# Forward pass of a four-layer graph attention network over sixteen graphs

A Trainium2 kernel in raw Bass, and a series of changes to it. Each change is traced through the code, then its result is given.

The kernel runs three attention layers and a final pairwise-scored attention layer over B = 16 graphs of N = 1024 nodes, with layer 3 of graph g interleaved slot by slot with layers 0 to 2 of graph g + 1. TensorE makes scores and products in PSUM. ScalarE and VectorE apply the leaky slope, the exponentials and the norms, and they share the `ring` units of layer 3. Each 128-row tile of probabilities is transposed in 32×32 blocks by `dve.transpose` into `blocks` or `blocks3`, and `move` then rearranges those blocks by DMA into `pairT` or `tile3T`, whose partitions are score columns that meet value rows in a matmul. Every engine has its own instruction stream, and explicit semaphores with running counts order reads and writes, among them `s_blocks`, `s_moved`, `s_pv`, `s_vec` and the turn counters for PSUM places.

## The inputs

The reference program's inputs, by name, type and shape:

~~~text
x: float32 [16, 1024, 64]
adj: int32 [16, 1024, 1024]
L0_gnn_W: float32 [64, 64]
L0_gnn_a: float32 [128]
L1_gnn_W: float32 [64, 64]
L1_gnn_a: float32 [128, 1]
L1_gnn_bias: float32 [1, 64]
L2_gnn_Wq: float32 [64, 512]
L2_gnn_bq: float32 [512]
L2_gnn_Wk: float32 [64, 512]
L2_gnn_bk: float32 [512]
L2_gnn_Wv: float32 [64, 512]
L2_gnn_bv: float32 [512]
L2_gnn_edge_bias: float32 [5, 8]
L2_gnn_Wp: float32 [512, 64]
L2_gnn_bp: float32 [64]
L3_gnn_lin_w: float32 [64, 64]
L3_gnn_lin_b: float32 [64]
L3_gnn_W_w: float32 [64, 128]
L3_gnn_a: float32 [64, 1]
~~~

## The kernel

This version passes the check below. Parts that the changes do not touch are left out, as marked.

~~~python
from contextlib import ExitStack
import concourse.bass as bass
from concourse import mybir
F32 = mybir.dt.float32
F32R = mybir.dt.float32r
BF16 = mybir.dt.bfloat16
I32 = mybir.dt.int32
ALU = mybir.AluOpType
ACT = mybir.ActivationFunctionType
AX = mybir.AxisListType
P = 128
B, N, F = 16, 1024, 64
NT = N // P
H, HP = 8, 4
TYPES = 5
HALF = N // 2
MASKED = -9.0e15
CODE = 2.0 ** -100
ALPHA = (0.2, 0.1, 0.2)
GAIN = tuple((1.0 - a) / a for a in ALPHA)
EPS = 1e-5
TILES_A = 2 * NT
TILES = TILES_A + H * NT
PAIRS = TILES // 2
PAIRS_A = TILES_A // 2
GROUPS = NT * 16
MOVE_DONE = 16 * 16
RING = 3
BASE = (6, 36)
BASE_2 = 66
GAP = 2
ACT_LAG, DVE_LAG = 2, 2
SPLIT = 66
def slot_of(m):
    layer, t = divmod(m, NT)
    if layer < 2:
        return BASE[layer] + t
    n = m - TILES_A
    return BASE_2 + n + GAP * (n // (2 * NT))
def last_of(pair):
    return slot_of(TILES_A + 2 * NT * pair + 2 * NT - 1)
TILE_AT = {slot_of(m): m for m in range(TILES)}
def steps_of_slots():
    steps, s = [], 0
    while len([u for u in steps if u is not None]) < GROUPS:
        m = TILE_AT.get(s, 0)
        skipped = m >= TILES_A and m % 2
        steps.append(None if skipped else len([u for u in steps if u is not None]))
        s += 1
    return steps
STEPS = steps_of_slots()
SLOTS = len(STEPS)
# ... lines 53 to 63 left out
PV_AT = products_at()
MOVE_AT = {slot_of(2 * k + 1) + DVE_LAG + 2: k for k in range(PAIRS)}
Q_AT = {last_of((h - 2) // 2) + 1 + h % 2: h for h in range(2, H)}
VW_AT = {last_of(p) + GAP + 7: p + 1 for p in range(HP - 1)}
END_2 = last_of(HP - 1)
COPY_AT = {slot_of(TILES_A + 2 * NT * p + 8 * c + 7) + 10 + (p == HP - 1 and c): (p, c) for p in range(HP) for c in range(2)}
HEADS_AT = {last_of(p) + 10 + (p == HP - 1): p for p in range(HP)}
XT2_AT, SIDE_AT = END_2 + 19, END_2 + 22
TOP_AT = {20 + 3 * t: t for t in range(NT)}
TOP_ALL_AT = 44
TOP3_AT = {STEPS.index(16 * T) + 1: T for T in range(NT)}
COPY3_AT = {STEPS.index(16 * T + 13) + 2: T for T in range(NT)}
LOAD_X_AT = 50
ADJ_AT = {110: 0, 112: 1, 128: 2, 131: 3, 134: 4, 140: 5, 147: 6, 156: 7}
def of_step(s):
    u = STEPS[s]
    return (None, None) if u is None else divmod(u, 16)
def uses_of(ring, tail, ahead):
    uses = []
    for s in range(SLOTS):
# ... lines 84 to 93 left out
        if ahead:
# ... lines 95 to 124 left out
            if s == SIDE_AT:
                uses += [("v3", 0), ("ucol", 0)]
    return uses
def numbered(uses, before):
    table = {name: n for n, name in enumerate(uses)}
    table.update({("before",) + name: n - len(before) for n, name in enumerate(before)})
    return table
FIRST_USES = uses_of(False, False, True)
BODY0_USES = uses_of(True, False, True)
BODY_USES = uses_of(True, True, True)
LAST_USES = uses_of(True, True, False) + [("pv3", NT), ("out3", 1)]
FIRST = numbered(FIRST_USES, [])
BODY0 = numbered(BODY0_USES, FIRST_USES)
BODY = numbered(BODY_USES, BODY_USES)
LAST = numbered(LAST_USES, BODY_USES)
assert len(BODY_USES) % 2 == 0
for each in (("v3", 0), ("ucol", 0), ("pv3", NT - 2)):
    assert BODY_USES.index(each) - len(BODY_USES) == BODY0_USES.index(each) - len(BODY0_USES)
def by_part(rows):
    return rows.rearrange("p (b c j) -> p c b j", c=4, j=32)
def not_first(a):
    return not isinstance(a, int) or a > 0
ACT_UNIT, DVE_UNIT, PE_STEP = 1.07, 0.69, 1.72
def side_work(s, ahead):
    act = dve = pe = 0.0
    T, kk = of_step(s)
    if kk is not None:
        act += 1.3 if kk == 3 else 0.0
        dve += 1.25 if kk == 5 else 0.0
        pe += {3: 0.8, 13: 1.1}.get(kk, 0.0)
    dve += 1.4 if s in TOP3_AT else 0.0
    act += 0.4 if s in COPY3_AT else 0.0
    act += {3: 1.0, 16: 0.6, 19: 0.7}.get(s, 0.0)
    dve += {4: 1.2, 17: 1.8, 18: 2.0, 19: 0.4, 20: 3.0, 23: 0.8}.get(s, 0.0)
    pe += {1: 1.8, 14: 1.8, 15: 1.1}.get(s, 0.0)
    if not ahead:
        return act, dve, pe
    if s in TILE_AT:
        pe += 1.3 if TILE_AT[s] >= TILES_A else 0.9
    if s in PV_AT:
        pe += 1.1 if PV_AT[s][1] is not None else 1.9
    act += (1.1 if s - ACT_LAG in TILE_AT else 0.0) + (1.3 if s - ACT_LAG - 1 in TILE_AT else 0.0)
    dve += (1.3 if s - DVE_LAG in TILE_AT else 0.0) + (1.25 if s - DVE_LAG - 2 in TILE_AT else 0.0)
    act += {4: 1.0, 5: 0.8}.get(s, 0.0)
    dve += {5: 1.2}.get(s, 0.0)
    pe += {2: 1.8, 3: 1.8}.get(s, 0.0)
    for layer in range(2):
        v = s - BASE[layer]
        act += {13: 0.6, 17: 0.6, 20: 0.6, 26: 1.0 + 2.0 * layer, 28: 1.0, 29: 1.0 - 0.2 * layer, 30: 0.3 * layer,
                31: 1.0 * layer}.get(v, 0.0)
        dve += {19: 3.4, 21: 4.0, 24: 0.8 + 0.8 * layer, 27: 1.2 * layer, 28: 1.2, 29: 1.2 * layer}.get(v, 0.0)
        pe += {17: 1.0, 24: 1.0, 26: 1.8, 27: 1.8, 28: 1.8 * layer, 29: 1.8 * layer}.get(v, 0.0)
    act += (1.0 if s - ACT_LAG in Q_AT else 0.0) + (1.0 if s - 2 in VW_AT else 0.0) + (0.6 if s in COPY_AT else 0.0)
# ... lines 178 to 199 left out
UNITS = {ahead: shared_units(ahead) for ahead in (False, True)}
def act_units(u, ahead):
    return UNITS[ahead][u]
def build(nc, x, xT, adj, W0, W0T, a0T, W1, W1T, a1T, bias1, WqT, bq, WkT, bk, WvT, bv, edge_bias, Wp, bp,
          lin_w, lin_wT, lin_b, W_wT, a3, out):
    with ExitStack() as ctx:
        def sb(name, shape, dt=F32):
            return ctx.enter_context(nc.sbuf_tensor(name, shape, dt))
        def sem(name):
            return ctx.enter_context(nc.semaphore(name))
        psum = ctx.enter_context(nc.psum_tensor("psum", [P, 8, HALF], F32))
        def banks(first):
            return psum[:, first:first + 2, :].rearrange("p a b -> p (a b)")
# ... lines 213 to 263 left out
        WS = sb("WS", [F, 2, F + 1])
        WD = sb("WD", [F, 2, P])
# ... lines 266 to 284 left out
        G = sb("G", [F + 1, 2, 2, F])
# ... lines 286 to 297 left out
        def two_of(first):
            return work[:, first:first + 2, :].rearrange("p a b -> p (a b)")
# ... lines 300 to 362 left out
        SETUP = 19
        FROM_ONE = (s_turn_free[0], s_turn_free[1], s_turned, s_ring_free, s_store)
        ONE = 1
        first = (FIRST, 0, 0)
        body0 = (BODY0, len(FIRST_USES) // 2, len(FIRST_USES) % 2)
        BEFORE_BODY = len(FIRST_USES) + len(BODY0_USES)
        def body(g):
            return (BODY, BEFORE_BODY // 2 + (g - 1) * (len(BODY_USES) // 2), BEFORE_BODY % 2)
        last = (LAST, BEFORE_BODY // 2 + (B - 2) * (len(BODY_USES) // 2), BEFORE_BODY % 2)
        def place(it, name):
            return turns[(it[2] + it[0][name]) % 2]
        def freed(it, name):
            return s_turn_free[(it[2] + it[0][name]) % 2]
        def uses_before(it, name):
            return ONE + it[1] + (it[2] + it[0][name]) // 2
        def fill(eng, it, name):
            eng.wait_ge(freed(it, name), uses_before(it, name))
        def filled(eng, it, name):
            eng.wait_ge(s_turned, ONE + 2 * it[1] + it[2] + it[0][name] + 1)
        def in_sbuf(eng, it, name):
            eng.wait_ge(freed(it, name), uses_before(it, name) + 1)
        block = ctx.enter_context(nc.Block())
        loads = []
        @block.sync
        def _(sp):
            def load(dst, src):
                loads.append(1)
                with nc.allow_non_contiguous_dma(reason="small constants"):
                    sp.dma_start(dst, src).then_inc(s_load, 16)
            def ready(sem_, value):
                if not isinstance(value, int):
                    value = sp.to_reg(value)
                    sp.wait_ge(s_setup, SETUP)
                sp.wait_ge(sem_, value)
            def load_x(a):
                sp.dma_start(x_in[:], x[bass.ds(a, 1)].rearrange("a (t p) f -> p (a t) f", p=P)).then_inc(s_xin, 16)
                sp.dma_start(xT_in, xT[bass.ds(a, 1)].rearrange("a f n -> f (a n)")).then_inc(s_xin, 16)
            def load_adj(a, t):
                sp.dma_start(adj_in[:, t % 2, :],
                             adj[bass.ds(a, 1), t * P:(t + 1) * P, :].rearrange("a p j -> p (a j)")).then_inc(s_adj[t % 2], 16)
            def next_adj(a, t):
                ready(s_adj_free, a * NT + t - 1)
                load_adj(a, t)
            def move(dst, src, done):
                parts = src.rearrange("p (c y) -> p c y", c=4)
                for turn_ in range(4):
                    for i in range(4):
                        c = (i + turn_) % 4
                        sp.dma_start(dst[32 * c:32 * c + 32, i, :], parts[32 * i:32 * i + 32, c, :]).then_inc(done, 16)
            def move_pair(a, k):
                ready(s_blocks, a * TILES + 2 * k + 2)
                if k >= 2:
                    ready(s_pv, a * PAIRS + k - 1)
                elif not_first(a):
                    ready(s_pv, a * PAIRS)
                move(pairT[k % 2].rearrange("p (i y) -> p i y", i=4), blocks[k % 2], s_moved[k % 8])
            def move_tile(g, T, it, used):
                ready(s_blocks3, g * NT + T + 1)
                if used is not None:
                    ready(freed(it, used), uses_before(it, used) + 1)
                move(tile3T.rearrange("p (i y) -> p i y", i=4), blocks3, s_moved3)
            def copy_mask(a, T):
                ready(s_mask_next, a * NT + NT)
                if not_first(a) or T >= 2:
                    ready(s_mask[T % 2], (a * (NT // 2) + T // 2) * 16)
                if not_first(a):
                    ready(s_top3, (a - 1) * NT + T + 1)
                sp.dma_start(mask[:, T, :], mask_next[:, T, :]).then_inc(s_mask[T % 2], 16)
            def store(g):
                ready(s_xn3, g * 2 + 2)
                sp.dma_start(out[bass.ds(g, 1)].rearrange("a (t p) f -> p (a t) f", p=P), yout[:]).then_inc(s_store, 16)
            def ahead(a, s, more):
                if s in MOVE_AT:
                    move_pair(a, MOVE_AT[s])
                if more and s == LOAD_X_AT:
                    ready(s_xin_free, a + 1)
                    load_x(a + 1)
                if more and s in ADJ_AT:
                    next_adj(a + 1, ADJ_AT[s])
# ... lines 442 to 484 left out
            for t in range(2, NT):
                sp.wait_ge(s_adj_free, t - 1)
                load_adj(0, t)
            for T in range(NT):
# ... lines 489 to 497 left out
            store(B - 1)
            sp.wait_ge(s_store, ONE + 16 * B)
        LOADED = 16 * len(loads)
        @block.tensor
        def _(pe):
            def turned(ins):
                ins.then_inc(s_turned, 1)
            pe.wait_ge(s_load, LOADED)
            pe.wait_ge(s_bv_wide, 1)
# ... lines 507 to 520 left out
            def both_ready(it, name, sem_, value):
                free = uses_before(it, name)
                if not isinstance(value, int):
                    free, value = pe.to_reg(free), pe.to_reg(value)
                    pe.wait_ge(s_setup, SETUP)
                pe.wait_ge(freed(it, name), free)
                pe.wait_ge(sem_, value)
            def turn_rows(dst, src, width=P):
                for t in range(NT):
                    mm = pe.transpose(dst[0:width, t * P:(t + 1) * P], src(t), ident[:])
                return mm
            def from_xT(dst, weights, src=xTa):
                for c in range(2):
                    mm = pe.matmul(dst[:, c * HALF:(c + 1) * HALF], weights, src[:, c * HALF:(c + 1) * HALF],
                                   start=True, stop=True)
                return mm
            def G_of(s):
                return G[:, s, :, :].rearrange("p a b -> p (a b)")
            def make_values(dst, src, w):
                for j in range(NT):
                    mm = pe.matmul(dst[:, j * P:j * P + w.shape[1]], src[:, j * P:(j + 1) * P], w, start=True, stop=True)
                return mm
            def column(a, it, layer):
                if layer == 0:
                    pe.wait_ge(s_xin, a * 32 + 32)
                else:
                    in_sbuf(pe, it, ("xTa", 0))
                fill(pe, it, ("column", layer))
                turned(from_xT(place(it, ("column", layer)), WD[:, layer, :], xTa[0:F, :] if layer else xT_in))
            def values_of(it, layer):
                fill(pe, it, ("values", layer))
                turned(make_values(place(it, ("values", layer)), xTa[0:F, :] if layer else xT_in, WS[:, layer, :]))
            def make_q(a, it, h):
                if h == 0:
                    pe.wait_ge(s_xTa, a + 1)
                fill(pe, it, ("q", h))
                for c in range(2):
                    half = slice(c * F, (c + 1) * F)
                    cols = slice(c * HALF, (c + 1) * HALF)
                    mm = pe.matmul(place(it, ("q", h))[:, cols], Aq[half, h, :, :].rearrange("p a b -> p (a b)"),
                                   x_half[c][:, cols], start=True, stop=True)
                turned(mm)
            def make_vw(it, pair):
                fill(pe, it, ("vw", pair))
                for j in range(NT // 2):
                    for k in range(2):
                        half = slice(k * F, (k + 1) * F)
                        rows_ = slice((j + k * NT // 2) * P, (j + k * NT // 2 + 1) * P)
                        mm = pe.matmul(place(it, ("vw", pair))[:, rows_], x_half[k][:, rows_],
                                       Cv[half, 2 * pair:2 * pair + 2, :].rearrange("p a b -> p (a b)"),
                                       start=True, stop=True)
                turned(mm)
# ... lines 573 to 597 left out
            def pair_arrived(a, k):
                pe.wait_ge(s_moved[k % 8], (a * (PAIRS // 8) + k // 8 + 1) * MOVE_DONE)
            def pv_pair(a, it, k):
                layer, p = divmod(k, NT // 2)
# ... lines 602 to 634 left out
            def turn_out_a(a, it, layer):
                fill(pe, it, ("outA", layer))
                pe.wait_ge(s_copied_a, a * 4 + 2 * layer + 2)
                turned(turn_rows(place(it, ("outA", layer)), lambda t: heads_T[:, t * P:(t + 1) * P]))
            def turn_x_a(a, it, layer):
                both_ready(it, ("xTa", layer), s_xn_a, a * 4 + 2 * layer + 2)
                dst = place(it, ("xTa", layer))
                if layer == 0:
                    turned(turn_rows(dst, lambda t: xdup[:, t, 0, :], F))
                else:
                    turned(turn_rows(dst, lambda t: xdup[:, t, :, :].rearrange("p a b -> p (a b)")))
            def make_beta(a):
                pe.wait_ge(s_copied_a, a * 4 + 4)
                for t in range(NT):
                    mm = pe.matmul(outT[:, t * H:(t + 1) * H], xTa[:, t * P:(t + 1) * P], cbeta[:], start=True, stop=True)
                mm.then_inc(s_beta, 1)
            def turn_heads(a, it, pair):
                fill(pe, it, ("heads", pair))
                pe.wait_ge(s_copied, a * 2 * HP + 2 * pair + 2)
                turned(turn_rows(place(it, ("heads", pair)), lambda t: heads_T[:, t * P:(t + 1) * P]))
            def turn_x2(a, it):
                both_ready(it, ("xT2", 0), s_xn2, a * 2 + 2)
                turned(turn_rows(place(it, ("xT2", 0)), lambda t: x2[:, t, :], F))
            def side_products(it):
                in_sbuf(pe, it, ("xT2", 0))
                fill(pe, it, ("v3", 0))
                turned(from_xT(place(it, ("v3", 0)), G_of(1)))
                fill(pe, it, ("ucol", 0))
                turned(from_xT(place(it, ("ucol", 0)), G_of(0)))
# ... lines 664 to 704 left out
            def ring_step(g, u):
# ... lines 706 to 717 left out
                if kk == (3 if T else 12):
                    if T == 0:
                        pe.wait_ge(freed(it3[0], ("column3", 0)), uses_before(it3[0], ("column3", 0)) + 1)
                    for c in range(2):
                        cols = slice(c * HALF, (c + 1) * HALF)
# ... lines 723 to 725 left out
            def column_3(it):
                in_sbuf(pe, it, ("before", "v3", 0))
                fill(pe, it, ("column3", 0))
                turned(from_xT(place(it, ("column3", 0)), lin3[0:F, :], v3[0:F, :]))
            def values_3(it):
                fill(pe, it, ("values3", 0))
                turned(make_values(place(it, ("values3", 0)), xTa[:], linT_s[:, :]))
            def pv_tile(g, T, it, name):
                if T == 0:
                    in_sbuf(pe, it, ("values3", 0))
                fill(pe, it, name)
                pe.wait_ge(s_moved3, (g * NT + T + 1) * MOVE_DONE)
                src = tile3T.rearrange("p (a b i) -> p b a i", a=4, i=32)
                for j in range(NT):
# ... lines 740 to 743 left out
            def turn_out3(it, name, copied):
                fill(pe, it, name)
                in_sbuf(pe, it, copied)
                turned(turn_rows(place(it, name), lambda t: heads3[t // 4][:, t % 4 * P:(t % 4 + 1) * P]))
# ... lines 748 to 767 left out
            layer3(0, body0, False, True)
            with pe.Fori(0, B - 2) as i:
                layer3(i + 1, body(i + 1), True, True)
            layer3(B - 1, last, True, False)
            pv_tile(B - 1, NT - 1, last, ("pv3", NT))
            turn_out3(last, ("out3", 1), ("pv3", NT))
        @block.scalar
        def _(act):
            act.wait_ge(s_const, 6)
            act.activation(warm[:], ident[0:1, 0:1], ACT.Exp)
            def column_high(it, layer):
                filled(act, it, ("column", layer))
                act.activation(columnA, place(it, ("column", layer)), ACT.Copy).then_inc(s_column_hi, 1)
            def values_copy(it, layer):
                filled(act, it, ("values", layer))
                parts = place(it, ("values", layer)).rearrange("p (j c) -> p j c", c=P)
                act.activation(values_a, parts[:, :, 0:F], ACT.Copy)
                act.activation(sbias[:].unsqueeze(2), parts[:, :, F:F + 1], ACT.Copy, scale=GAIN[layer])\
                   .then_inc(freed(it, ("values", layer)), 1)
            def relu(a, it, m):
                layer, t = divmod(m, NT)
                if layer < 2:
                    bias, gain = sbias[:, t:t + 1], GAIN[layer]
                    if t == 0:
                        in_sbuf(act, it, ("values", layer))
# ... lines 793 to 803 left out
                filled(act, it, ("a", m))
                act.activation(probs[m % 3], place(it, ("a", m)), ACT.Relu, bias=bias, scale=gain).then_inc(s_relu, 1)
            def exps(it, m):
                layer, t = divmod(m, NT)
                sums = rowsum[:, 0, t:t + 1]
                if layer >= 2:
                    pair, n = divmod(m - TILES_A, 2 * NT)
                    sums = rowsum[:, pair % 2, n:n + 1]
                in_sbuf(act, it, ("a", m))
                act.activation(probs[m % 3], probs[m % 3], ACT.Exp, bias=least[:, m % 4:m % 4 + 1], scale=-1.0,
                               accum_out=sums).then_inc(s_probs, 1)
            def copy_out_a(a, layer, c):
                act.wait_ge(s_pv, a * PAIRS + layer * NT // 2 + 2 * c + 2)
                cols = slice(c * HALF, (c + 1) * HALF)
                act.activation(heads_T[:, cols], outT[:, cols], ACT.Copy).then_inc(s_copied_a, 1)
            def elu_a(a, layer):
                act.wait_ge(s_min_a, a * 2 + layer + 1)
                act.activation(zb[:], zb[:], ACT.Exp).then_inc(s_elu_a, 1)
            def x_turned_a(it, layer):
                filled(act, it, ("xTa", layer))
                src = place(it, ("xTa", layer))
                ins = act.activation(xTa[0:F, :], src[0:F, :], ACT.Copy)
                if layer == 0:
                    ins.then_inc(freed(it, ("xTa", 0)), 1)
                else:
                    act.activation(x_half[1], src[F:P, :], ACT.Copy).then_inc(s_xTa, 1)
                    act.activation(x_split[:], src, ACT.Copy).then_inc(s_split_hi, 1)
            def q_high(it, h):
                filled(act, it, ("q", h))
                act.activation(q_hi[:, h % 2, :], place(it, ("q", h)), ACT.Identity, bias=q_bias[:, h:h + 1])\
                   .then_inc(s_q_hi, 1)
            def beta_copy(a):
                act.wait_ge(s_beta, a + 1)
                act.activation(beta4[:].rearrange("p a b -> p (a b)"), outT[:, 0:NT * H], ACT.Copy).then_inc(s_beta4, 1)
            def vw_copy(it, pair):
                filled(act, it, ("vw", pair))
                act.activation(vw[:].rearrange("p a b -> p (a b)"), place(it, ("vw", pair)), ACT.Copy)\
                   .then_inc(freed(it, ("vw", pair)), 1)
            def copy_out(a, pair, c):
                if pair and c == 0:
                    act.wait_ge(s_acc, a * HP + pair + 1)
                act.wait_ge(s_pv, a * PAIRS + PAIRS_A + NT * pair + 4 * c + 4)
                cols = slice(c * HALF, (c + 1) * HALF)
                act.activation(heads_T[:, cols], outT[:, cols], ACT.Copy).then_inc(s_copied, 1)
            def x2_turned(it):
                filled(act, it, ("xT2", 0))
                act.activation(xTa[0:F, :], place(it, ("xT2", 0))[0:F, :], ACT.Copy).then_inc(freed(it, ("xT2", 0)), 1)
            def tiles(a, it, s):
                if s - ACT_LAG in TILE_AT:
                    relu(a, it, TILE_AT[s - ACT_LAG])
                if s - ACT_LAG - 1 in TILE_AT:
                    exps(it, TILE_AT[s - ACT_LAG - 1])
# ... lines 856 to 888 left out
            def exp3(g, T):
                act.wait_ge(s_top3, g * NT + T + 1)
                act.activation(probs3[:], probs3[:], ACT.Exp, bias=top3[:], scale=-1.0,
                               accum_out=rowsum3[:, T:T + 1]).then_inc(s_probs3, 1)
            def copy_tile3(g, T, it, name):
                if T == NT // 2:
                    act.wait_ge(s_store, ONE + g * 16)
                filled(act, it, name)
                act.activation(heads3[T // 4][:, T % 4 * P:(T % 4 + 1) * P], place(it, name)[:, 0:P], ACT.Copy)\
                   .then_inc(freed(it, name), 1)
            def elu3(g):
                act.wait_ge(s_min3, g + 1)
                act.activation(zb3, zb3, ACT.Exp).then_inc(s_elu3, 1)
            def column_3(it):
                filled(act, it, ("column3", 0))
                act.activation(column3[:], place(it, ("column3", 0)), ACT.Copy).then_inc(s_column3_hi, 1)
            def values_3(it):
                filled(act, it, ("values3", 0))
                act.activation(values3[:], place(it, ("values3", 0)).rearrange("p (j c) -> p j c", c=P)[:, :, 0:F],
                               ACT.Copy).then_inc(freed(it, ("values3", 0)), 1)
            def side_copies(g, it):
                filled(act, it, ("before", "v3", 0))
                if not_first(g):
                    act.wait_ge(s_ring_dve, g * GROUPS)
                    act.wait_ge(s_ring_act, g * GROUPS)
                act.activation(v3[:], place(it, ("before", "v3", 0)), ACT.Copy, scale=mag[:, 0:1])\
                   .then_inc(freed(it, ("before", "v3", 0)), 1)
                filled(act, it, ("before", "ucol", 0))
                src = place(it, ("before", "ucol", 0)).rearrange("p (a b) -> p a b", b=32)
                act.activation(ucol[0:F, :, :], src[0:F, :, 0:16], ACT.Copy, scale=mag[0:F, 0:1]).then_inc(s_ucol_act, 1)
                act.wait_ge(s_ucol_act, g + 1)
                act.wait_ge(s_ucol_dve, g + 1)
            def ring_units(g, u, more):
                T, kk = divmod(u, 16)
                if u >= 3:
                    act.wait_ge(s_ring_free, ONE + g * GROUPS + u - 2)
                elif not_first(g):
                    act.wait_ge(s_ring_free, ONE + g * GROUPS - (u == 0))
                for q in act_units(u, more):
                    ins = act.activation(ring[u % RING][q], v3[:], ACT.Relu, bias=ucol[:, 4 * T + q, kk:kk + 1])
                ins.then_inc(s_ring_act, 1)
            def layer3(g, it, tail, more):
                side_copies(g, it)
                for s in range(SLOTS):
# ... lines 933 to 945 left out
                    T = COPY3_AT.get(s)
# ... lines 947 to 965 left out
        def _(dve):
            chain = [0, 0]
            def link(ins):
                chain[0] += 1
                ins.then_inc(s_vec, 1)
                dve.wait_ge(s_vec, chain[1] + chain[0])
            def ready(sem_, value):
                if not isinstance(value, int):
                    value = dve.to_reg(value)
                    dve.wait_ge(s_setup, SETUP)
                dve.wait_ge(sem_, value)
            setup_count = [0]
            def done(ins):
                setup_count[0] += 1
                ins.then_inc(s_setup, 1)
            for each in FROM_ONE:
                dve.sem_inc(each, ONE)
# ... lines 983 to 1014 left out
            SETUP_STEPS = chain[0]
# ... lines 1016 to 1022 left out
                dve.wait_ge(s_adj_free, t + 1)
                dve.tensor_tensor(codes, codes, no_edge[:], ALU.add).then_inc(s_first_mask, 1)
                dve.wait_ge(s_first_mask, t + 1)
                dve.sem_inc(s_mask_next, 1)
            TYPED = H * NT * (2 + 2 * 2 * (TYPES - 2))
            typed_base = [0, 0]
            def typed(ins):
                typed_base[1] += 1
                ins.then_inc(s_typed, 1)
                ready(s_typed, typed_base[0] + typed_base[1])
            def column_low(a, it, layer):
                dve.wait_ge(s_column_hi, a * 2 + layer + 1)
                low = columnA[F:P, :]
                dve.tensor_tensor(low, place(it, ("column", layer))[F:P, :], low.bitcast(F32), ALU.subtract)\
                   .then_inc(freed(it, ("column", layer)), 1)
            def split_low(a, it):
                dve.wait_ge(s_split_hi, a + 1)
                dve.tensor_tensor(x_split[F:P, :], place(it, ("xTa", 1))[F:P, :], x_split[F:P, :].bitcast(F32),
                                  ALU.subtract).then_inc(freed(it, ("xTa", 1)), 1)
            def q_low(a, it, h):
                dve.wait_ge(s_q_hi, a * H + h + 1)
                dve.scalar_tensor_tensor(out=q_lo[:, h % 2, :], in0=place(it, ("q", h)), scalar=q_bias[:, h:h + 1],
                                         in1=q_hi[:, h % 2, :].bitcast(F32), op0=ALU.add,
                                         op1=ALU.subtract).then_inc(freed(it, ("q", h)), 1)
            def leaky(a, it, m, flagged):
                layer = m // NT
                src = place(it, ("a", m))
                if layer < 2 or not flagged:
                    ready(s_relu, a * TILES + m + 1)
                    dve.tensor_tensor_reduce(probs[m % 3], src, probs[m % 3], -ALPHA[min(layer, 2)], 3.0e38, ALU.add,
                                             ALU.min, least[:, m % 4:m % 4 + 1]).then_inc(freed(it, ("a", m)), 1)
                    return
                n = m - TILES_A
                t, h = divmod(n % (2 * NT), 2)
                head = 2 * (n // (2 * NT)) + h
                scaled = probs[m % 3]
                ready(s_relu, a * TILES + m + 1)
                typed(dve.tensor_scalar(scaled, src, GAIN[2], beta4[:, t, head:head + 1], ALU.mult, ALU.add))
                for k in range(2, TYPES):
                    for cols in (slice(0, HALF), slice(HALF, N)):
# ... lines 1063 to 1067 left out
                dve.tensor_tensor_reduce(scaled, scaled, scaled, -0.5 / GAIN[2], 3.0e38, ALU.add, ALU.min,
                                         least[:, m % 4:m % 4 + 1]).then_inc(freed(it, ("a", m)), 1)
            def blocks_of(a, m):
                k = m // 2
                if m % 2 == 0 and k >= 2:
                    dve.wait_ge(s_moved[(k - 2) % 8], (a * (PAIRS // 8) + (k - 2) // 8 + 1) * MOVE_DONE)
                elif m % 2 == 0 and not_first(a):
                    dve.wait_ge(s_moved[6 + k], a * (PAIRS // 8) * MOVE_DONE)
                dve.wait_ge(s_probs, a * TILES + m + 1)
                dst = blocks[k % 2].rearrange("p (c b t i) -> p c b t i", c=4, t=2, i=32)
                dve.transpose(dst[:, :, :, m % 2, :], by_part(probs[m % 3])).then_inc(s_blocks, 1)
            def single_out(it, name, y, low, sums, bias, res, done):
                single_read(it, name, y, sums)
                in_sbuf(dve, it, name)
                single_elu(y, low, bias, res, done)
            def single_read(it, name, y, sums):
                link(dve.reciprocal(rinv[:, 0:NT], sums))
                filled(dve, it, name)
                dve.tensor_reduce(y, place(it, name).rearrange("p (t h f) -> p t f h", h=2, f=F), AX.X, ALU.add)\
                   .then_inc(freed(it, name), 1)
            def single_elu(y, low, bias, res, done):
                link(dve.tensor_tensor(y, y, rinv[:, 0:NT].unsqueeze(2).to_broadcast([P, NT, F]), ALU.mult))
                if bias is not None:
                    link(dve.tensor_tensor(y, y, bias[:].unsqueeze(1).to_broadcast([P, NT, F]), ALU.add))
                dve.tensor_scalar(low, y, 0.0, None, ALU.min).then_inc(done, 1)
                link(dve.scalar_tensor_tensor(out=y, in0=y, scalar=0.0, in1=res, op0=ALU.max, op1=ALU.add))
            def elu_add(y, low):
                link(dve.scalar_tensor_tensor(out=y, in0=low, scalar=-1.0, in1=y, op0=ALU.add, op1=ALU.add))
            def norm(y, centred, var):
                for t in range(NT):
                    ins = dve.bn_stats(stats[:, t, :], y[:, t, :])
                chain[0] += 1
                ins.then_inc(s_vec, 1)
                ready(s_vec, chain[1] + chain[0])
                for t in range(NT):
                    ins = dve.bn_aggr(mean_var[:, t, :], stats[:, t, :])
                link(ins)
                dve.tensor_scalar(rstd[:], mean_var[:, :, 1], EPS, None, ALU.add).then_inc(var, 1)
                link(dve.tensor_tensor(centred, y, mean_var[:, :, 0:1].to_broadcast([P, NT, F]), ALU.subtract))
            def scaled_to(places, centred, done):
                for half in (slice(0, NT // 2), slice(NT // 2, NT)):
                    for dst in places:
                        ins = dve.tensor_tensor(dst[:, half, :], centred[:, half, :],
                                                rstd[:, half].unsqueeze(2).to_broadcast([P, NT // 2, F]), ALU.mult)
                    ins.then_inc(done, 1)
            def top_of(a, t):
                if t == 0:
                    dve.wait_ge(s_mask_next, a * NT + NT)
                dve.tensor_reduce(top_codes[:, t:t + 1], mask_next[:, t, :], AX.X, ALU.max)
            def pair_out(a, it, pair):
                link(dve.reciprocal(rinv[:], rowsum[:, pair % 2, :]))
                if pair:
                    dve.wait_ge(s_acc, a * HP + pair + 1)
                filled(dve, it, ("heads", pair))
                dve.tensor_tensor(z2.rearrange("p t h f -> p (t h) f"),
                                  place(it, ("heads", pair)).rearrange("p (t f) -> p t f", f=F),
                                  rinv[:].unsqueeze(2).to_broadcast([P, 2 * NT, F]), ALU.mult)\
                   .then_inc(freed(it, ("heads", pair)), 1)
            def last_pair(it):
                in_sbuf(dve, it, ("heads", HP - 1))
                for k in range(2):
                    link(dve.tensor_tensor(acc[:], acc[:], z2[:, :, k, :], ALU.add))
            def tiles(a, it, s, flagged):
                if s - DVE_LAG - 2 in TILE_AT:
                    blocks_of(a, TILE_AT[s - DVE_LAG - 2])
                if s - DVE_LAG in TILE_AT:
                    leaky(a, it, TILE_AT[s - DVE_LAG], flagged)
# ... lines 1135 to 1174 left out
            def top_tile3(g, T):
                ready(s_ring_free, ONE + g * GROUPS + (T + 1) * 16)
                ready(s_mask[T % 2], (g * (NT // 2) + T // 2 + 1) * 16)
                dve.tensor_tensor_reduce(probs3[:], score3, mask[:, T, :], -1.0, 3.0e38, ALU.add, ALU.min,
                                         top3[:]).then_inc(s_top3, 1)
            def blocks_tile3(g, T):
                if T or not_first(g):
                    dve.wait_ge(s_moved3, (g * NT + T) * MOVE_DONE)
                dve.wait_ge(s_probs3, g * NT + T + 1)
                dve.transpose(blocks3.rearrange("p (c b i) -> p c b i", c=4, i=32), by_part(probs3))\
                   .then_inc(s_blocks3, 1)
            def out3_elu(it, name):
                in_sbuf(dve, it, name)
                single_elu(yout[:], zb3, None, x2_res[:], s_min3)
            def norm3(g):
                dve.wait_ge(s_elu3, g + 1)
                elu_add(yout[:], zb3)
                norm(yout[:], zb3, s_var3)
            def final3(g):
                dve.wait_ge(s_rstd3, g + 1)
                scaled_to((yout[:],), zb3, s_xn3)
# ... lines 1196 to 1207 left out
            def column_3(g, it):
                dve.wait_ge(s_column3_hi, g + 1)
                low = column3[F:P, :]
                dve.tensor_tensor(low, place(it, ("column3", 0))[F:P, :], low.bitcast(F32), ALU.subtract)\
                   .then_inc(freed(it, ("column3", 0)), 1)
            def ring_units(g, u, more):
                T, kk = divmod(u, 16)
                if u >= 3:
                    dve.wait_ge(s_ring_free, ONE + g * GROUPS + u - 2)
                elif not_first(g):
                    dve.wait_ge(s_ring_free, ONE + g * GROUPS - (u == 0))
                for q in [q for q in range(4) if q not in act_units(u, more)]:
                    ins = dve.tensor_scalar(ring[u % RING][q], v3[:], ucol[:, 4 * T + q, kk:kk + 1], 0.0, ALU.add, ALU.max)
                ins.then_inc(s_ring_dve, 1)
            def last_top(g, s, tail):
                T = TOP3_AT.get(s)
                if T:
                    top_tile3(g, T - 1)
                elif T == 0 and tail:
                    top_tile3(g - 1, NT - 1)
# ... lines 1228 to 1267 left out
            def layer3(g, it, tail, more):
                side_copies(g, it)
                if more:
                    slots(g, it, tail, g + 1, False, range(SPLIT))
                    either_slots(g, it, tail, g + 1)
                else:
                    slots(g, it, tail, None, False, range(SLOTS))
            AHEAD_LINKS, TAIL_LINKS = 24, 7
# ... lines 1276 to 1282 left out
            LINKED = SETUP_STEPS + 2 * AHEAD_LINKS + 1
            LINKS = AHEAD_LINKS + 1 + TAIL_LINKS
# ... lines 1285 to 1297 left out
        def _(pool):
# ... lines 1299 to 1308 left out
            pool.wait_ge(s_const, 3)
            pool.memset(xTa[F:F + 1, :], 1.0).then_inc(s_const, 1)
            pool.wait_ge(s_const, 4)
            pool.memset(pick[:], 0.0).then_inc(s_const, 1)
            pool.memset(lin3[:], 0.0).then_inc(s_const, 1)
            pool.wait_ge(s_setup, SETUP)
            def ready(sem_, value):
                if not isinstance(value, int):
                    value = pool.to_reg(value)
                    pool.wait_ge(s_setup, SETUP)
                pool.wait_ge(sem_, value)
# ... lines 1320 to 1330 left out
            def largest(a):
                at = pool.to_reg(a + 1)
                pool.wait_ge(s_setup, SETUP)
                pool.wait_ge(s_top, at)
                pool.partition_all_reduce(top_code[:, 1:2], top_code[:, 0:1], P, bass.bass_isa.ReduceOp.max)\
                    .then_inc(s_top_all, 1)
                pool.wait_ge(s_setup, SETUP)
                pool.wait_ge(s_top_all, at)
                pool.tensor_scalar(flag[:], top_code[:, 1:2], 0.0, 1.0 / CODE, ALU.max, ALU.mult)\
                    .then_inc(s_flag, 1)
            def inverse_deviation(var, done, count):
                pool.wait_ge(var, count)
                pool.tensor_tensor(rstd[:], rstd[:], neg_half[:], ALU.pow).then_inc(done, 1)
            def add_pair(a, it, pair):
                for k in range(2):
                    if k == 0:
                        in_sbuf(pool, it, ("heads", pair))
                        pool.wait_ge(s_acc, a * HP + pair + 1)
                    else:
                        pool.wait_ge(s_accA, a * (HP - 1) + pair + 1)
                    pool.tensor_tensor(acc[:], acc[:], z2[:, :, k, :], ALU.add).then_inc(
                        s_accA if k == 0 else s_acc, 1)
# ... lines 1353 to 1380 left out
            inverse_deviation(s_var3, s_rstd3, B)
_INS = ['x', 'xT', 'adj', 'W0', 'W0T', 'a0T', 'W1', 'W1T', 'a1T', 'bias1', 'WqT', 'bq', 'WkT', 'bk', 'WvT', 'bv',
        'edge_bias', 'Wp', 'bp', 'lin_w', 'lin_wT', 'lin_b', 'W_wT', 'a3']
def kernel(x, adj, L0_gnn_W, L0_gnn_a, L1_gnn_W, L1_gnn_a, L1_gnn_bias, L2_gnn_Wq, L2_gnn_bq, L2_gnn_Wk, L2_gnn_bk,
           L2_gnn_Wv, L2_gnn_bv, L2_gnn_edge_bias, L2_gnn_Wp, L2_gnn_bp, L3_gnn_lin_w, L3_gnn_lin_b, L3_gnn_W_w,
           L3_gnn_a):
    import numpy as np
    import concourse.bacc as bacc
    from concourse.bass_utils import run_bass_kernel_spmd
    def t(a):
        return np.ascontiguousarray(np.asarray(a).T)
    x = np.asarray(x)
    data = dict(
        x=x, xT=np.ascontiguousarray(x.transpose(0, 2, 1)), adj=adj,
        W0=L0_gnn_W, W0T=t(L0_gnn_W), a0T=t(np.asarray(L0_gnn_a).reshape(2, F)),
        W1=L1_gnn_W, W1T=t(L1_gnn_W), a1T=t(np.asarray(L1_gnn_a).reshape(2, F)), bias1=L1_gnn_bias,
        WqT=t(L2_gnn_Wq), bq=L2_gnn_bq, WkT=t(L2_gnn_Wk), bk=L2_gnn_bk, WvT=t(L2_gnn_Wv), bv=L2_gnn_bv,
        edge_bias=L2_gnn_edge_bias, Wp=L2_gnn_Wp, bp=L2_gnn_bp,
        lin_w=L3_gnn_lin_w, lin_wT=t(L3_gnn_lin_w), lin_b=L3_gnn_lin_b, W_wT=t(L3_gnn_W_w), a3=L3_gnn_a)
    nc = bacc.Bacc("TRN2", target_bir_lowering=False, num_devices=1, dynamic_dma_scratch_size=1024)
    arrays, args = {}, []
    for name in _INS:
        a = np.ascontiguousarray(data[name])
        arrays[f"in_{name}"] = a
        args.append(nc.dram_tensor(f"in_{name}", a.shape, mybir.dt.from_np(a.dtype), kind="ExternalInput").ap())
    args.append(nc.dram_tensor("out", (B, N, F), F32, kind="ExternalOutput").ap())
    build(nc, *args)
    r = run_bass_kernel_spmd(nc, [arrays], core_ids=[0])
    return r.results[0]["out"]
~~~

## The check

Each version is built for the chip and then run in the instruction-level simulator with its race detector on. The run must end, and the outputs must be finite and agree with the reference within bounds. A version can fail by a data race (a PSUM bank conflict among them), a semaphore race, a deadlock, NaN or inf, wrong values, a read of memory that it has not written, or a refusal by the build. The simulator fills memory that was never written with NaN and refuses most reads of bytes that still belong to an earlier tile.

## Change 1, to the kernel above

~~~diff
--- before.py
+++ after.py
@@ -24,7 +24,7 @@
 PAIRS = TILES // 2
 PAIRS_A = TILES_A // 2
 GROUPS = NT * 16
-MOVE_DONE = 16 * 16
+MOVE_DONE = 4 * 16
 RING = 3
 BASE = (6, 36)
 BASE_2 = 66
~~~

The constant `MOVE_DONE`, the semaphore count by which waits recognise one finished move, goes from 16 * 16 to 4 * 16, while `move` keeps its sixteen DMAs. Two things are to be checked: whether the waits on `s_moved` and `s_moved3` in `pair_arrived` and `pv_tile` cover all of `pairT` and `tile3T`, and whether those in `blocks_of` and `blocks_tile3` cover every read of `blocks` and `blocks3`.

`move` issues 4 × 4 = 16 DMAs, each with `.then_inc(done, 16)`, so one finished move is worth 256. `pair_arrived(0, 0)` now waits for `s_moved[0]` at 64, and `pv_tile` for tile 0 of graph 0 waits for `s_moved3` at 64. The Trainium skill's DMA page says that DMAs in flight on one semaphore fill its count together, so a partial count does not tell which bytes have landed. At 64, at most four of the sixteen DMAs that fill `pairT[0]` can have added their full 16, and the same holds for `tile3T`.

`blocks_of(0, 4)` has k = 2 and waits for `s_moved[0]` at (0 + 0 + 1) * 64 before `dve.transpose` overwrites `blocks[0]`. All sixteen DMAs of move 0 read `blocks[0]` and raise that semaphore. The first four can meet the wait, and so can later ones, so VectorE may write while other pieces are still being read.

The waits of `blocks_tile3` on `s_moved3` have the same fault, but they belong to layer 3 of graph 0, which follows that graph's pair moves. The wait on `s_moved[0]` is therefore a semaphore race already in the first pass.

Verdict: it fails with a semaphore race.

Result: the version failed with a semaphore race.

~~~text
SemaphoreRace: DVE (I-16617) waits for semaphore $130 s_pair_moved0 >= 64, which can be met by SP (I-114) (incremented it to 16), SP (I-115) (incremented it to 32), SP (I-116) (incremented it to 48), SP (I-117) (incremented it to 64) and also by SP (I-118) (incremented it to 80), SP (I-119) (incremented it to 96), SP (I-120) (incremented it to 112), SP (I-121) (incremented it to 128): on hardware the wait may pass after either.
~~~

## Change 2, to the kernel above

~~~diff
--- before.py
+++ after.py
@@ -24,7 +24,7 @@
 PAIRS = TILES // 2
 PAIRS_A = TILES_A // 2
 GROUPS = NT * 16
-MOVE_DONE = 16 * 16
+MOVE_DONE = 4 * 16
 RING = 3
 BASE = (6, 36)
 BASE_2 = 66
@@ -142,6 +142,10 @@
     assert BODY_USES.index(each) - len(BODY_USES) == BODY0_USES.index(each) - len(BODY0_USES)
 def by_part(rows):
     return rows.rearrange("p (b c j) -> p c b j", c=4, j=32)
+def in_tiles(columns):
+    return columns.rearrange("p (b r c) -> p b c r", r=32, c=4)
+def tile_order(rows):
+    return rows.rearrange("p (b c r) -> p b c r", c=4, r=32)
 def not_first(a):
     return not isinstance(a, int) or a > 0
 ACT_UNIT, DVE_UNIT, PE_STEP = 1.07, 0.69, 1.72
@@ -405,10 +409,8 @@
                 load_adj(a, t)
             def move(dst, src, done):
                 parts = src.rearrange("p (c y) -> p c y", c=4)
-                for turn_ in range(4):
-                    for i in range(4):
-                        c = (i + turn_) % 4
-                        sp.dma_start(dst[32 * c:32 * c + 32, i, :], parts[32 * i:32 * i + 32, c, :]).then_inc(done, 16)
+                for i in range(4):
+                    sp.dma_start(dst[:, i, :], parts[32 * i:32 * i + 32, :, :]).then_inc(done, 16)
             def move_pair(a, k):
                 ready(s_blocks, a * TILES + 2 * k + 2)
                 if k >= 2:
@@ -777,7 +779,7 @@
             act.activation(warm[:], ident[0:1, 0:1], ACT.Exp)
             def column_high(it, layer):
                 filled(act, it, ("column", layer))
-                act.activation(columnA, place(it, ("column", layer)), ACT.Copy).then_inc(s_column_hi, 1)
+                act.activation(tile_order(columnA), in_tiles(place(it, ("column", layer))), ACT.Copy).then_inc(s_column_hi, 1)
             def values_copy(it, layer):
                 filled(act, it, ("values", layer))
                 parts = place(it, ("values", layer)).rearrange("p (j c) -> p j c", c=P)
@@ -827,7 +829,7 @@
                     ins.then_inc(freed(it, ("xTa", 0)), 1)
                 else:
                     act.activation(x_half[1], src[F:P, :], ACT.Copy).then_inc(s_xTa, 1)
-                    act.activation(x_split[:], src, ACT.Copy).then_inc(s_split_hi, 1)
+                    act.activation(tile_order(x_split[:]), in_tiles(src), ACT.Copy).then_inc(s_split_hi, 1)
             def q_high(it, h):
                 filled(act, it, ("q", h))
                 act.activation(q_hi[:, h % 2, :], place(it, ("q", h)), ACT.Identity, bias=q_bias[:, h:h + 1])\
@@ -911,7 +913,7 @@
                 if not_first(g):
                     act.wait_ge(s_ring_dve, g * GROUPS)
                     act.wait_ge(s_ring_act, g * GROUPS)
-                act.activation(v3[:], place(it, ("before", "v3", 0)), ACT.Copy, scale=mag[:, 0:1])\
+                act.activation(tile_order(v3[:]), in_tiles(place(it, ("before", "v3", 0))), ACT.Copy, scale=mag[:, 0:1])\
                    .then_inc(freed(it, ("before", "v3", 0)), 1)
                 filled(act, it, ("before", "ucol", 0))
                 src = place(it, ("before", "ucol", 0)).rearrange("p (a b) -> p a b", b=32)
@@ -1032,13 +1034,13 @@
                 ready(s_typed, typed_base[0] + typed_base[1])
             def column_low(a, it, layer):
                 dve.wait_ge(s_column_hi, a * 2 + layer + 1)
-                low = columnA[F:P, :]
-                dve.tensor_tensor(low, place(it, ("column", layer))[F:P, :], low.bitcast(F32), ALU.subtract)\
+                low = tile_order(columnA[F:P, :])
+                dve.tensor_tensor(low, in_tiles(place(it, ("column", layer))[F:P, :]), low.bitcast(F32), ALU.subtract)\
                    .then_inc(freed(it, ("column", layer)), 1)
             def split_low(a, it):
                 dve.wait_ge(s_split_hi, a + 1)
-                dve.tensor_tensor(x_split[F:P, :], place(it, ("xTa", 1))[F:P, :], x_split[F:P, :].bitcast(F32),
-                                  ALU.subtract).then_inc(freed(it, ("xTa", 1)), 1)
+                low = tile_order(x_split[F:P, :])
+                dve.tensor_tensor(low, in_tiles(place(it, ("xTa", 1))[F:P, :]), low.bitcast(F32), ALU.subtract).then_inc(freed(it, ("xTa", 1)), 1)
             def q_low(a, it, h):
                 dve.wait_ge(s_q_hi, a * H + h + 1)
                 dve.scalar_tensor_tensor(out=q_lo[:, h % 2, :], in0=place(it, ("q", h)), scalar=q_bias[:, h:h + 1],
@@ -1390,8 +1392,9 @@
     def t(a):
         return np.ascontiguousarray(np.asarray(a).T)
     x = np.asarray(x)
+    columns = np.asarray(adj).reshape(B, N, NT, 32, 4).transpose(0, 1, 2, 4, 3).reshape(B, N, N)
     data = dict(
-        x=x, xT=np.ascontiguousarray(x.transpose(0, 2, 1)), adj=adj,
+        x=x, xT=np.ascontiguousarray(x.transpose(0, 2, 1)), adj=columns,
         W0=L0_gnn_W, W0T=t(L0_gnn_W), a0T=t(np.asarray(L0_gnn_a).reshape(2, F)),
         W1=L1_gnn_W, W1T=t(L1_gnn_W), a1T=t(np.asarray(L1_gnn_a).reshape(2, F)), bias1=L1_gnn_bias,
         WqT=t(L2_gnn_Wq), bq=L2_gnn_bq, WkT=t(L2_gnn_Wk), bk=L2_gnn_bk, WvT=t(L2_gnn_Wv), bv=L2_gnn_bv,
~~~

Each move becomes four DMAs over all 128 destination partitions, `MOVE_DONE` follows, and adjacency and score columns are permuted within each tile. Two things are to be checked: whether the partition order that `move` writes into `pairT` and `tile3T` undoes the order of `in_tiles`, and whether every operand indexed by score columns, among them `columnA`, `x_split`, `v3` and `mask`, uses that one order.

`dve.transpose` through `by_part` puts probability column 128b + 32c + r of row 32i + x on source partition 32i + r, part c. The new `move` pairs `parts[32 * i:32 * i + 32, :, :]` with `dst[:, i, :]` in element order, 32 × 4 runs against 128 partitions, so that column lands on partition 4r + c. `tile_order(...)` written from `in_tiles(...)` stores node 128b + 4r + c at column 128b + 32c + r. Partition 4r + c of `pairT` and `tile3T` therefore holds node 4r + c, which is the row order of the values, whose sources `xT_in`, `xTa` and `x_half` stay plain.

`columnA`, `x_split` and `v3` are all filled through that pair. `column_low` and `split_low` subtract with both operands in it. `column3` and the ring are computed column by column from `v3` and inherit its order. The host's `transpose(0, 1, 2, 4, 3)` puts edge 4r + c at 32c + r, so `mask` agrees when `top_tile3` adds it to `score3`. `ucol` and `beta4` index rows, which stay put.

Four DMAs of 16 make 64 = `MOVE_DONE`, so every wait on `s_moved` and `s_moved3` counts whole moves.

Verdict: it passes the check.

Result: the version passed the check.

## Change 3, to the kernel above

~~~diff
--- before.py
+++ after.py
@@ -1390,8 +1390,9 @@
     def t(a):
         return np.ascontiguousarray(np.asarray(a).T)
     x = np.asarray(x)
+    columns = np.asarray(adj).reshape(B, N, NT, 32, 4).transpose(0, 1, 2, 4, 3).reshape(B, N, N)
     data = dict(
-        x=x, xT=np.ascontiguousarray(x.transpose(0, 2, 1)), adj=adj,
+        x=x, xT=np.ascontiguousarray(x.transpose(0, 2, 1)), adj=columns,
         W0=L0_gnn_W, W0T=t(L0_gnn_W), a0T=t(np.asarray(L0_gnn_a).reshape(2, F)),
         W1=L1_gnn_W, W1T=t(L1_gnn_W), a1T=t(np.asarray(L1_gnn_a).reshape(2, F)), bias1=L1_gnn_bias,
         WqT=t(L2_gnn_Wq), bq=L2_gnn_bq, WkT=t(L2_gnn_Wk), bk=L2_gnn_bk, WvT=t(L2_gnn_Wv), bv=L2_gnn_bv,
~~~

The host code now permutes the columns of `adj` within each group of 128 before passing it to the kernel, whose own code is unchanged. Two things are to be checked: whether the column order of `mask` and `mask_next` equals that of the scores made from `columnA`, `x_split` and `v3`, and whether the rows that `move` delivers to `pairT` and `tile3T` line up with the value rows.

`columnA`, `x_split` and `v3` are filled column for column from their PSUM places, so score column 128b + n belongs to node 128b + n. `load_adj` brings the rows of `adj` in host order, and `copy_mask` copies `mask_next[:, T, :]` to `mask[:, T, :]` column for column. The host now puts the edge to node 128b + 4r + c at column 128b + 32c + r. In the first tile, column 1 (c = 0, r = 1) carries the edge to node 4. The two orders agree only where 31c = 3r, which is at columns 0 and 127 of each 128. `top_tile3` adds `score3` and `mask[:, T, :]` by position, so 126 of every 128 scores get another node's edge.

`by_part` and `dve.transpose` put column 128b + 32c + j on source partition 32i + j, part c. `move` writes `dst[32 * c:32 * c + 32, i, :]`, so the column arrives on partition 32c + j. That is the partition of the same node's value row, so this place holds and does not undo the first. The softmax keeps and drops the wrong neighbours, and the output values are wrong.

Verdict: it gives wrong values.

Result: the version gave wrong values.

~~~text
output 0 (16, 1024, 64): relative error 1.262e+00 (under 2e-2 is asked for); farthest at (2, 449, 22): 5.538593292236328 for -1.7050725221633911
~~~

## Change 4, on top of change 2

~~~diff
--- before.py
+++ after.py
@@ -913,7 +913,7 @@
                 if not_first(g):
                     act.wait_ge(s_ring_dve, g * GROUPS)
                     act.wait_ge(s_ring_act, g * GROUPS)
-                act.activation(tile_order(v3[:]), in_tiles(place(it, ("before", "v3", 0))), ACT.Copy, scale=mag[:, 0:1])\
+                act.activation(v3[:], place(it, ("before", "v3", 0)), ACT.Copy, scale=mag[:, 0:1])\
                    .then_inc(freed(it, ("before", "v3", 0)), 1)
                 filled(act, it, ("before", "ucol", 0))
                 src = place(it, ("before", "ucol", 0)).rearrange("p (a b) -> p a b", b=32)
~~~

In `side_copies`, the activation that fills `v3` goes back to a plain copy, without `tile_order` and `in_tiles`. Two things are to be checked: whether the columns of `score3` stand in the same order as those of `mask` when `top_tile3` adds them, and whether the rows of `tile3T` after `move` meet the matching rows of `values3` in `pv_tile`.

`v3` now holds node 128b + n at column 128b + n. `ring_units` makes each ring unit from `v3[:]` column by column, and `column_3` makes its product from `v3[0:F, :]`, so `score3` stands in plain order. The host still passes `columns`, where position 128b + 32c + r carries the edge to node 128b + 4r + c, and `copy_mask` keeps that order in `mask`. `top_tile3` adds the two by position. Column 1 of a tile then joins the score of node 1 with the edge to node 4. Only columns 0 and 127 of each 128 agree.

`dve.transpose` into `blocks3` and the four-DMA `move` carry column 128b + 32c + r to partition 4r + c of `tile3T`. Column 1 arrives on partition 4, where `values3`, made from the plain `xTa`, has the row of node 4. The weight computed from node 1's score thus multiplies node 4's value. The mask fits the value rows, but the scores fit neither.

Layers 0 to 2 do not read `v3` and stay consistent. Layer 3 writes the output, so its values are wrong.

Verdict: it gives wrong values.

Result: the version gave wrong values.

~~~text
output 0 (16, 1024, 64): relative error 3.945e-01 (under 2e-2 is asked for); farthest at (13, 339, 30): -0.9427168965339661 for 2.300081253051758
~~~

## Change 5, on top of change 2

~~~diff
--- before.py
+++ after.py
@@ -24,7 +24,7 @@
 PAIRS = TILES // 2
 PAIRS_A = TILES_A // 2
 GROUPS = NT * 16
-MOVE_DONE = 4 * 16
+MOVE_DONE = 16 * 16
 RING = 3
 BASE = (6, 36)
 BASE_2 = 66
~~~

The constant `MOVE_DONE` is set back to 16 * 16, while `move` keeps its four DMAs, each adding 16 to its semaphore. Two things are to be checked: whether `s_moved` can reach the counts awaited in `pair_arrived` and `blocks_of`, and whether `s_moved3` can reach those awaited in `pv_tile` and `blocks_tile3`.

`move` issues four DMAs of 16, so move 0 raises `s_moved[0]` to 64. `pair_arrived(0, 0)` waits for 256 on it, and so does `blocks_of(0, 4)`, where k = 2 gives `s_moved[0]` and (0 + 0 + 1) * 256. Moves k = 0, 8, 16 and 24 are the first four on that semaphore, and 256 needs them all. VectorE has transposed tiles 0 to 3 without a wait on a move, so `s_blocks` is 4. The sync queue has issued moves 0 and 1, which needed 2 and 4, and now stands in `move_pair(0, 2)` at `ready(s_blocks, 6)`. Tiles 4 and 5 would supply those two counts, but VectorE waits before tile 4 for moves queued behind move 2. The circle is closed, with TensorE parked on the same 256.

`s_moved3` has the same shortage: the move of tile 0 gives 64, `pv_tile` for T = 0 and `blocks_tile3` for T = 1 want 256, and the next move needs `s_blocks3` at 2. Layer 3 of graph 0 comes after the pair moves, so execution stops at the first circle, a deadlock.

Verdict: it deadlocks.

Result: the version deadlocked.

~~~text
DeadlockException: Deadlock detected!
simulate(): machine quiescent with 41 timeline(s) still parked — deadlock:
  core 0 I-10805: parked on SemWait { wait: SyncWait { sync_type: semaphore, id: 129, ant_name: Some("s_blocks"), wait_mode: sem_ge_imm, wait_value: Some(5), wait_reg: None }, receive_overhead_ns: 4 }
  core 0 I-124: parked on SemWait { wait: SyncWait { sync_type: semaphore, id: 129, ant_name: Some("s_blocks"), wait_mode: sem_ge_imm, wait_value: Some(6), wait_reg: None }, receive_overhead_ns: 0 }
  core 0 I-14313: parked on SemWait { wait: SyncWait { sync_type: semaphore, id: 130, ant_name: Some("s_pair_moved0"), wait_mode: sem_ge_imm, wait_value: Some(256), wait_reg: None }, receive_overhead_ns: 11 }
[cut]
~~~
